# A change to a kernel

A Trainium2 kernel in raw Bass. Each change is traced through the code before it is run; then its result is given, and at the end why.

## The inputs

From the reference program:

~~~python
kernel_name = 'mk_metaformer_d4_conv_nchw256_r4_b543c5'
~~~

The reference program's inputs, by name, type and shape:

~~~text
x: float32 [8, 64, 32, 32]
L0_conv_bn_gamma: float32 [64]
L0_conv_bn_beta: float32 [64]
L0_conv_wk: float32 [64, 64]
L0_conv_bk: float32 [64]
L0_conv_wq: float32 [64, 64]
L0_conv_bq: float32 [64]
L0_conv_wv: float32 [64, 64]
L0_conv_bv: float32 [64]
L0_conv_w_fc1: float32 [2, 2]
L0_conv_b_fc1: float32 [2]
L0_conv_w_fc2: float32 [2, 2]
L0_conv_b_fc2: float32 [2]
L0_conv_w_se: float32 [2]
L0_conv_b_se: float32 []
L0_conv_w_rep: float32 [64, 64]
L0_conv_b_rep: float32 [64]
L0_ffn_gate_w: float32 [64, 16]
L0_ffn_gate_b: float32 [16]
L0_ffn_w1: float32 [16, 64, 128]
L0_ffn_w2: float32 [16, 64, 128]
L0_ffn_w3: float32 [16, 128, 64]
L1_conv_w1: float32 [16, 64]
L1_conv_w2: float32 [64, 16]
L1_conv_w_exp: float32 [8, 16]
L1_conv_weight: float32 [8, 64, 64, 3, 3]
L1_ffn_Wg: float32 [64, 8]
L1_ffn_bg: float32 [8]
L1_ffn_W1: float32 [8, 64, 256]
L1_ffn_b1: float32 [8, 256]
L1_ffn_W2: float32 [8, 256, 64]
L1_ffn_b2: float32 [8, 64]
L2_conv_conv_w: float32 [16, 64]
L2_conv_conv_b: float32 [16]
L2_conv_conv_k_w: float32 []
L2_conv_conv_k_b: float32 []
L2_conv_conv_k2_w: float32 []
L2_conv_conv_k2_b: float32 []
L2_conv_conv_kernel_w: float32 [25]
L2_conv_conv_kernel_b: float32 [25]
L2_conv_conv_kernel2_w: float32 [9]
L2_conv_conv_kernel2_b: float32 [9]
L2_conv_fuse_w: float32 [32, 16]
L2_conv_fuse_b: float32 [32]
L2_conv_adap_b: float32 [16]
L2_conv_atrous_b: float32 [16]
L2_ffn_Wg: float32 [64, 8]
L2_ffn_bg: float32 [8]
L2_ffn_W1: float32 [8, 64, 256]
L2_ffn_b1: float32 [8, 256]
L2_ffn_W2: float32 [8, 256, 64]
L2_ffn_b2: float32 [8, 64]
L3_conv_offset_w: float32 [18, 64, 3, 3]
L3_conv_offset_b: float32 [18]
L3_conv_deform_w: float32 [64, 64, 3, 3]
L3_conv_gn_gamma: float32 [64]
L3_conv_gn_beta: float32 [64]
L3_ffn_gate_w: float32 [64, 16]
L3_ffn_gate_b: float32 [16]
L3_ffn_w1: float32 [16, 64, 128]
L3_ffn_w2: float32 [16, 64, 128]
L3_ffn_w3: float32 [16, 128, 64]
~~~

## The kernel

This version passes the check below. Parts that the changes do not touch are left out, as marked.

~~~python
from contextlib import ExitStack
import numpy as np
import concourse.bass as bass
from concourse import mybir
ALU = mybir.AluOpType
ACT = mybir.ActivationFunctionType
F32 = mybir.dt.float32
F32R = mybir.dt.float32r
AX = mybir.AxisListType
P = 128
B, C, H, W = 8, 64, 32, 32
HALVES = 2
IMAGES = B // HALVES
PIX = H * W
N = IMAGES * PIX
TILES = N // P
BANK = 512
HEADS = 2
HK = C // HEADS
CM = 16
class Mixture:
    def __init__(self, experts, hidden):
        self.experts, self.hidden = experts, hidden
SWIGLU = Mixture(experts=16, hidden=128)
GELU = Mixture(experts=8, hidden=256)
CHUNK = BANK
CHUNKS = N // CHUNK
CHUNK_TILES = CHUNK // P
LOWEST = -3.0e38
LN_TILES = 4
def spread(ap, axis, count):
    shape = list(ap.shape)
    shape.insert(axis, count)
    return ap.unsqueeze(axis).broadcast_to(shape)
def layer_norm(k, turn, eps, loads, router=None, stats=None):
    nc, x, xn = k.nc, k.x, k.xn
    WIDE = LN_TILES * P
    STEPS = N // WIDE
    ROWS = LN_TILES * HALVES
    t = turn * STEPS
    s, g = k.ln, k.gt
    with ExitStack() as ctx:
        def sb(name, shape):
            return ctx.enter_context(nc.sbuf_tensor(f"ln{turn}_{name}", shape, F32))
        def ps(name, shape):
            return ctx.enter_context(nc.psum_tensor(f"ln{turn}_{name}", shape, F32))
# ... lines 47 to 52 left out
        if router:
            top_two, w, tokens = router
# ... lines 55 to 57 left out
        def _(sp):
            if turn == 0:
                for j in range(1, IMAGES):
                    load_image(k, sp, j)
            for to, source, semaphore in loads:
                sp.dma_start(to, source).then_inc(semaphore, 16)
        def cols(i):
            return slice(i * WIDE, (i + 1) * WIDE)
# ... lines 66 to 71 left out
        def _(pe):
            def means(i):
                if i >= 2:
                    pe.wait_ge(s.squared, t + i - 1)
                if turn == 0:
# ... lines 77 to 89 left out
            def scales(i):
# ... lines 91 to 93 left out
                for q in range(LN_TILES):
                    last = pe.matmul(wide[:, i % 2, q * P:(q + 1) * P], k.rows[:, q * P:(q + 1) * P],
# ... lines 96 to 104 left out
            if turn == 0:
                pe.wait_ge(k.constants, k.constants_all)
            staggered(means, variances, scales, *([route] if router else []))
            if turn == 0:
                pe.wait_ge(k.more_constants, 16 * 2)
        @block.scalar
        def _(act):
# ... lines 112 to 123 left out
            def highs(i):
                act.wait_ge(s.normed, t + i + 1)
                act.copy(tokens[0][:, cols(i)], xn[:, cols(i)]).then_inc(g.high, 1)
            staggered(squares, deviations, *([highs] if router else []))
        if router:
            @block.gpsimd
            def _(pool):
                size = w.first.shape[1]
                pieces = [slice(i * size // STEPS, (i + 1) * size // STEPS) for i in range(STEPS)]
                pool.wait_ge(w.loaded, w.all)
                for i in range(STEPS):
                    pool.tensor_copy(w.high[:, pieces[i]], w.first[:, pieces[i]]).then_inc(g.w_high, 1)
                for i in range(STEPS):
                    pool.wait_ge(g.w_high, k.mixtures * STEPS + i + 1)
                    pool.tensor_tensor(w.low[:, pieces[i]], w.first[:, pieces[i]],
                                       w.high[:, pieces[i]].bitcast(F32), ALU.subtract)
                    pool.wait_ge(g.high, k.mixtures * STEPS + i + 1)
                    pool.tensor_tensor(tokens[1][:, cols(i)], xn[:, cols(i)],
                                       tokens[0][:, cols(i)].bitcast(F32), ALU.subtract)
        @block.vector
        def _(dve):
# ... lines 145 to 149 left out
            def norm(i):
                dve.wait_ge(s.centred, t + i + 1)
                dve.wait_ge(s.wide, t + i + 1)
                dve.tensor_tensor(xn[:, cols(i)], xn[:, cols(i)], wide[:, i % 2, :],
                                  ALU.mult).then_inc(s.normed, 1)
# ... lines 155 to 170 left out
class TopTwo:
    STEPS = 17
    def __init__(self, k, ctx, m):
        def sb(name, shape):
            return ctx.enter_context(k.nc.sbuf_tensor(f"gt{k.mixtures}_{name}", shape, F32))
# ... lines 176 to 186 left out
    def pick(self, dve, i):
        k, E, T = self.k, self.experts, self.tiles
# ... lines 189 to 192 left out
        self.done(dve, dve.tensor_tensor(rank[:], equal[:], spread(k.countdown[:, 0:E], 1, T), ALU.mult))
        self.done(dve, dve.tensor_reduce(place[:], rank[:], AX.X, ALU.max))
        self.done(dve, dve.tensor_tensor(hot[:], rank[:], spread(place[:], 2, E), ALU.is_equal))
        if i == 0:
            self.done(dve, dve.scalar_tensor_tensor(out=logits[:], in0=hot[:], scalar=LOWEST, in1=logits[:],
                                                    op0=ALU.mult, op1=ALU.add))
        else:
            dve.tensor_tensor(self.small[:, 0, :], best[:], self.best[0][:], ALU.subtract).then_inc(k.gt.gap, 1)
    def exponential(self, act):
        act.wait_ge(self.k.gt.gap, self.k.mixtures + 1)
        act.activation(self.small[:, 1, :], self.small[:, 0, :], ACT.Exp).then_inc(self.k.gt.exp, 1)
    def gates(self, dve):
        k, E, T, small = self.k, self.experts, self.tiles, self.small
        dve.wait_ge(k.gt.exp, k.mixtures + 1)
        self.done(dve, dve.tensor_scalar(small[:, 2, :], small[:, 1, :], 1.0, None, ALU.add))
        self.done(dve, dve.reciprocal(small[:, 3, :], small[:, 2, :]))
        self.done(dve, dve.tensor_tensor(small[:, 2, :], small[:, 1, :], small[:, 3, :], ALU.mult))
        self.done(dve, dve.tensor_tensor(self.equal[:], self.one_hot[0][:], spread(small[:, 3, :], 2, E), ALU.mult))
        self.done(dve, dve.tensor_tensor(self.rank[:], self.one_hot[1][:], spread(small[:, 2, :], 2, E), ALU.mult))
        self.done(dve, dve.tensor_tensor(k.gate[:, 0:T * E].rearrange("p (t e) -> p t e", e=E), self.equal[:],
                                         self.rank[:], ALU.add))
        assert self.step == (k.mixtures + 1) * self.STEPS
def half(h):
    return slice(h * C, (h + 1) * C)
def chunk(i):
    return slice(i * CHUNK, (i + 1) * CHUNK)
class Gates:
    SLOTS = 4
    def __init__(self, k, ctx, E, name):
        self.k, self.E, self.s = k, E, k.mx
        self.spread = ctx.enter_context(k.nc.sbuf_tensor(name + "gates", [P, self.SLOTS, CHUNK], F32))
        self.own = k.gate[:, 0:HALVES * TILES * E].rearrange("p (t w) -> p t w", w=HALVES * E)
        self.rows = k.xn[0:HALVES * E, :]
        self.board = k.board[0:HALVES * E, :]
    def turn(self, pe, i, turned):
        for q in range(CHUNK_TILES):
            last = pe.transpose(turned[0:HALVES * self.E, q * P:(q + 1) * P],
                                self.own[:, i * CHUNK_TILES + q, :], self.k.identity[:])
        last.then_inc(self.s.turned.semaphore, 1)
    def keep(self, act, i, turned):
        self.s.turned.wait(act, i + 1)
        act.copy(self.rows[:, chunk(i)], turned[0:HALVES * self.E, :]).then_inc(self.s.rows.semaphore, 1)
    def post(self, sp, i):
        self.s.rows.wait(sp, i + 1)
        sp.dma_start(self.board[:, chunk(i)], self.rows[:, chunk(i)]).then_inc(self.s.posted.semaphore, 16)
    def spread_out(self, sp, n):
        i, e = n // self.E, n % self.E
        if e == 0:
            self.s.posted.wait(sp, 16 * (i + 1))
        if n >= self.SLOTS:
            self.s.gated.wait(sp, n - self.SLOTS + 1)
        for h in range(HALVES):
            row = h * self.E + e
            sp.dma_start(self.spread[half(h), n % self.SLOTS, :],
                         self.board[row, chunk(i)].partition_broadcast(C)).then_inc(
                             self.s.gate[n % self.SLOTS].semaphore, 16)
    def wait(self, dve, n):
        self.s.gate[n % self.SLOTS].wait(dve, 16 * HALVES * (n // self.SLOTS + 1))
    def serve(self, sp, last_layer):
        k, s, E = self.k, self.s, self.E
        self.post(sp, 0)
        for n in range(CHUNKS * E):
            i, e = n // E, n % E
            self.spread_out(sp, n)
            if e == E // 2 and i + 1 < CHUNKS:
                self.post(sp, i + 1)
            if last_layer and e == E // 2 and i >= 1:
                self.store(sp, i - 1)
        if last_layer:
            self.store(sp, CHUNKS - 1)
            sp.wait_ge(k.stored, 16 * HALVES * CHUNKS)
    def store(self, sp, i):
        k = self.k
        self.s.added.wait(sp, self.E * (i + 1))
        j, at = i * CHUNK // PIX, i * CHUNK % PIX
        for h in range(HALVES):
            sp.dma_start(k.out[h * IMAGES + j, :, at:at + CHUNK], k.x[half(h), chunk(i)]).then_inc(k.stored, 16)
    def count(self):
        s, steps = self.s, CHUNKS * self.E
        for gate in s.gate:
            gate.base += 16 * HALVES * (steps // self.SLOTS)
        for signal, count in ((s.turned, CHUNKS), (s.rows, CHUNKS), (s.posted, 16 * CHUNKS), (s.gated, steps),
                              (s.added, steps)):
            signal.base += count
# ... lines 277 to 290 stand in the diff
        return ctx.enter_context(nc.sbuf_tensor(name + n, shape, F32))
# ... lines 292 to 325 stand in the diff
                s.gated.wait(pe, n - 1 if e != TURN_AT + 1 or i + 1 >= CHUNKS else n)
            if e == TURN_AT + 2 and i + 1 < CHUNKS:
                s.rows.wait(pe, i + 2)
            for h in range(HALVES):
# ... lines 330 to 364 stand in the diff
            if n >= GATED:
                s.added.wait(dve, n - GATED + 1)
            dve.tensor_tensor(gated[:, n % GATED, :], out[:, slot(n), :], gates.spread[:, n % gates.SLOTS, :],
                              ALU.mult).then_inc(s.gated.semaphore, 1)
# ... lines 369 to 379 stand in the diff
            s.gated.wait(pool, n + 1)
            if n >= 1:
                s.added.wait(pool, n)
            place = x[:, chunk(n // E)]
            pool.tensor_tensor(place, place, gated[:, n % GATED, :], ALU.add).then_inc(s.added.semaphore, 1)
    @block.sync
# ... lines 386 to 398 stand in the diff
    def sb(n, shape):
        return ctx.enter_context(nc.sbuf_tensor(name + n, shape, F32))
# ... lines 401 to 456 stand in the diff
            e = n % E
            s.third.wait(dve, n + 1)
# ... lines 459 to 465 stand in the diff
            top_two.pick(dve, i)
        top_two.gates(dve)
        for n in range(STEPS):
            gate(n)
    @block.gpsimd
    def _(pool):
        for n in range(STEPS):
            s.gated.wait(pool, n + 1)
            if n >= 1:
                s.added.wait(pool, n)
            place = x[:, chunk(n // E)]
            pool.tensor_tensor(place, place, gated[:, n % GATED, :], ALU.add).then_inc(s.added.semaphore, 1)
    @block.sync
    def _(sp):
        gates.serve(sp, last_layer)
    gates.count()
    for signal, count in ((s.first, STEPS * F), (s.act, STEPS * F), (s.third, STEPS)):
        signal.base += count
def conv0(k, layer, turn):
    nc, x, xn, s = k.nc, k.x, k.xn, k.c0
    QUADS = HALVES * HEADS
    GROUP = 4
    GROUPS = TILES // GROUP
    with ExitStack() as ctx:
        def sb(name, shape):
            return ctx.enter_context(nc.sbuf_tensor("c0_" + name, shape, F32))
        wk, wqv, cols = sb("wk", [P, P]), sb("wqv", [P, 2 * P]), sb("cols", [P, 5])
        bqv, wrep, fc = sb("bqv", [P, 2 * P]), sb("wrep", [HK, HEADS * C]), sb("fc", [1, 14])
        halves, quads, heads = sb("halves", [P, P]), sb("quads", [P, QUADS]), sb("heads", [P, P])
        gamma, beta, bk, b_rep, b_se = (cols[:, i:i + 1] for i in range(5))
        loads = layer_loads(k, [(wk, "c0_wk"), (wqv, "c0_wqv"), (cols, "c0_cols"), (wrep, "c0_wrep"), (fc, "c0_fc"),
                  (halves, "halves"), (quads, "quads"), (heads, "heads")], [(bqv, "c0_bqv")])
        assert LN_TILES * P == BANK
        stats = sb("stats", [P, N // BANK, 6])
        layer_norm(k, turn, 1e-6, loads, stats=stats)
        batch_norm(k, stats, halves, gamma, beta)
        key = sb("key", [P, N])
        qv = sb("qv", [P, TILES, 2 * P])
        key_t = sb("key_t", [P, TILES, P])
        query = sb("query", [P, N])
        key_max, key_sum = sb("key_max", [P, IMAGES]), sb("key_sum", [P, IMAGES])
        key_scale = sb("key_scale", [P, IMAGES])
        q_max, q_sum = sb("q_max", [P, TILES, QUADS]), sb("q_sum", [P, TILES, QUADS])
        context, rows = sb("context", [P, IMAGES, HK]), sb("rows", [P, IMAGES])
        tiny = sb("tiny", [1, 8, 2 * HALVES * IMAGES * HEADS])
        gate_row = sb("gate_row", [1, IMAGES * P])
        context_t = sb("context_t", [HK, IMAGES, P])
        matrix = sb("matrix", [P, IMAGES, P])
        ps = ctx.enter_context(nc.psum_tensor("c0_ps", [P, 8, BANK], F32))
        key_ps = ps[:, 0:2, :]
        block = ctx.enter_context(nc.Block())
        def q_quarter(r):
            return qv[:, r * 8:(r + 1) * 8, 0:P].rearrange("p t (g c) -> p t g c", c=HK)
        @block.tensor
        def _(pe):
            for c in range(N // BANK):
                if c >= 2:
                    pe.wait_ge(s.key, c - 1)
                pe.matmul(ps[:, c % 2, :], wk[:], xn[:, c * BANK:(c + 1) * BANK],
                          start=True, stop=True).then_inc(s.key_ps, 1)
            for g in range(GROUPS):
                if g >= 2:
                    pe.wait_ge(s.qv, g - 1)
                for t in range(GROUP):
                    tile = g * GROUP + t
                    last = pe.matmul(ps[:, 2 + 2 * (g % 2) + t // 2, (t % 2) * 2 * P:(t % 2 + 1) * 2 * P],
                                     xn[:, tile * P:(tile + 1) * P], wqv[:], start=True, stop=True)
                last.then_inc(s.qv_ps, 1)
            for g in range(2 * GROUPS):
                if g < GROUPS:
                    pe.wait_ge(s.key_exp, g // 2 + 1)
                else:
                    pe.wait_ge(s.q_soft, (g - GROUPS) // 2 + 1)
                if g >= 2:
                    pe.wait_ge(s.turned, g - 1)
                for t in range(GROUP):
# ... lines 542 to 545 left out
                if g == GROUPS + 1:
                    pe.wait_ge(s.turned, GROUPS)
# ... lines 548 to 555 left out
            for j in range(IMAGES):
                last = pe.matmul(ps[0:1, 1, j * QUADS:(j + 1) * QUADS], rows[:, j:j + 1], quads[:],
# ... lines 558 to 577 left out
            pe.wait_ge(s.turned, 2 * GROUPS)
# ... lines 579 to 590 left out
        def _(act):
# ... lines 592 to 603 left out
            for g in range(2 * GROUPS):
# ... lines 605 to 607 left out
                act.copy(to, ps[:, 6 + g % 2, :]).then_inc(s.turned, 1)
# ... lines 609 to 611 left out
        def _(dve):
# ... lines 613 to 631 left out
            for r in range(4):
# ... lines 633 to 635 left out
                dve.tensor_tensor(q_quarter(r), q_quarter(r), spread(q_max[:, r * 8:(r + 1) * 8, :], 3, HK),
                                  ALU.mult).then_inc(s.q_soft, 1)
# ... lines 638 to 641 left out
            for g in range(QUADS):
                q = slice(g * HK, (g + 1) * HK)
                last = dve.tensor_tensor(context[q], product[q, :, q], spread(key_scale[q, :], 2, HK), ALU.mult)
            done(last)
            dve.tensor_reduce(rows[:], context[:], AX.X, ALU.add).then_inc(s.small, 1)
# ... lines 647 to 650 left out
            for i, (wo, bo) in enumerate(((0, 4), (6, 10))):
                w4 = fc[:, wo:wo + 4].rearrange("p (m n) -> p m n", n=HEADS)
                prod = tiny[:, 1, 0:32].rearrange("p (t m n) -> p t m n", m=HEADS, n=HEADS)
                done(dve.tensor_tensor(prod, spread(source.rearrange("p (t n) -> p t n", n=HEADS), 2, HEADS),
                                       spread(w4, 1, BT), ALU.mult))
# ... lines 656 to 668 left out
            done(dve.tensor_tensor(tiny[:, 1, 0:16].rearrange("p (t n) -> p t n", n=HEADS),
                                   tiny[:, 7, 0:16].rearrange("p (t n) -> p t n", n=HEADS),
                                   spread(fc[:, 12:14], 1, BT), ALU.mult))
# ... lines 672 to 674 left out
            dve.tensor_tensor(context[:], context[:], spread(ps[:, 1, 32:32 + IMAGES], 2, HK),
                              ALU.mult).then_inc(s.small, 1)
# ... lines 677 to 680 left out
            for h in range(HALVES):
                q = slice(h * C, (h + 1) * C)
# ... lines 683 to 690 left out
    return turn + 1
def batch_norm(k, stats, halves, gamma, beta):
    nc, xn, s = k.nc, k.xn, k.bn
    with ExitStack() as ctx:
        own = ctx.enter_context(nc.sbuf_tensor("bn_own", [P, 4], F32))
        both = ctx.enter_context(nc.sbuf_tensor("bn_both", [P, 8], F32))
        ps = ctx.enter_context(nc.psum_tensor("bn_ps", [P, 2], F32))
        block = ctx.enter_context(nc.Block())
        @block.tensor
        def _(pe):
            pe.wait_ge(s.own, 1)
            pe.wait_ge(k.fetched_sem, k.fetched)
            pe.matmul(ps[:], halves[:], own[:, 0:2], start=True, stop=True).then_inc(s.both, 1)
# ... lines 704 to 709 left out
        def _(dve):
# ... lines 711 to 716 left out
            done(dve.bn_aggr(own[:, 2:4], stats[:]))
            dve.tensor_copy(own[:, 0:1], own[:, 2:3])
            dve.scalar_tensor_tensor(out=own[:, 1:2], in0=own[:, 2:3], scalar=own[:, 2:3], in1=own[:, 3:4],
                                     op0=ALU.mult, op1=ALU.add).then_inc(s.own, 1)
            dve.wait_ge(s.both, 1)
            done(dve.tensor_copy(both[:, 0:2], ps[:]))
            dve.scalar_tensor_tensor(out=both[:, 2:3], in0=both[:, 0:1], scalar=both[:, 0:1], in1=both[:, 1:2],
                                     op0=ALU.mult, op1=ALU.subtract).then_inc(s.neg_var, 1)
            dve.wait_ge(s.dev, 1)
            done(dve.reciprocal(both[:, 4:5], both[:, 3:4]))
            done(dve.tensor_tensor(both[:, 5:6], both[:, 4:5], gamma, ALU.mult))
            done(dve.tensor_tensor(both[:, 6:7], both[:, 0:1], both[:, 5:6], ALU.mult))
            done(dve.tensor_tensor(both[:, 7:8], beta, both[:, 6:7], ALU.subtract))
            dve.tensor_scalar(xn[:], xn[:], both[:, 5:6], both[:, 7:8], ALU.mult, ALU.add)
def conv1(k, layer, turn):
    nc, x, xn, s = k.nc, k.x, k.xn, k.c1
    EXPERTS, RED, POOL, TAPS = 8, 16, 4, 9
# ... lines 734 to 739 left out
    with ExitStack() as ctx:
        def sb(name, shape):
            return ctx.enter_context(nc.sbuf_tensor("c1_" + name, shape, F32))
# ... lines 743 to 746 left out
        layer_norm(k, turn, 1e-6, loads)
# ... lines 748 to 755 left out
        ps = ctx.enter_context(nc.psum_tensor("c1_ps", [P, RING, BANK], F32))
# ... lines 757 to 795 left out
        def _(dve):
# ... lines 797 to 807 left out
            done(dve.tensor_scalar(cell_mean[:].rearrange("p j c -> p (j c)"), tiny[:, 64:128],
                                   1.0 / (CELL * CELL), None, ALU.mult))
            dve.wait_ge(k.fetched_sem, k.fetched)
            done(dve.tensor_tensor(product[:], spread(cell_mean[:], 2, EXPERTS),
                                   spread(wexp[:].rearrange("p (k c) -> p k c", c=CELLS), 1, IMAGES), ALU.mult))
            done(dve.tensor_reduce(expert[:], product[:], AX.X, ALU.add))
            dve.tensor_tensor(expert[:], expert[:], spread(tiny[:, 0:IMAGES], 2, EXPERTS),
                              ALU.mult).then_inc(s.logit, 1)
            dve.wait_ge(s.routing, 1)
            dve.wait_ge(s.cleared, 2)
            for j in range(IMAGES):
                done(dve.tensor_scalar(mixed[:, j], weight[:, 0], routing[:, j, 0:1], None, ALU.mult))
                for e in range(1, EXPERTS - 1):
                    done(dve.scalar_tensor_tensor(out=mixed[:, j], in0=weight[:, e], scalar=routing[:, j, e:e + 1],
                                                  in1=mixed[:, j], op0=ALU.mult, op1=ALU.add))
                e = EXPERTS - 1
                for h in range(HALVES):
                    q = slice(h * C, (h + 1) * C)
                    last = dve.scalar_tensor_tensor(out=kernel[q, j, :, q], in0=by_tap(weight[q, e]),
                                                    scalar=routing[q, j, e:e + 1], in1=by_tap(mixed[q, j]),
                                                    op0=ALU.mult, op1=ALU.add)
# ... lines 829 to 833 left out
    return turn + 1
def conv2(k, layer, turn):
    nc, x, xn, s = k.nc, k.x, k.xn, k.c2
    K, TAPS, A, ATAPS = 5, 25, 3, 9
# ... lines 838 to 840 left out
    with ExitStack() as ctx:
        def sb(name, shape):
            return ctx.enter_context(nc.sbuf_tensor("c2_" + name, shape, F32))
        w, cols = sb("w", [P, Q]), sb("cols", [P, 4])
        row = sb("row", [P, 2 * TAPS + 2 * ATAPS + 4])
# ... lines 846 to 848 left out
        layer_norm(k, turn, 1e-6, loads)
# ... lines 850 to 858 left out
        def _(pe):
# ... lines 860 to 871 left out
            for c in range(2 * IMAGES):
                j, y = c // 2, (c % 2) * HALF
                q = slice(j * Q, (j + 1) * Q)
# ... lines 875 to 913 left out
        def _(dve):
# ... lines 915 to 923 left out
            for o, n, b in ((0, TAPS, 0), (TAPS, ATAPS, 2 * TAPS)):
                scalars = 2 * (TAPS + ATAPS) + (0 if o == 0 else 2)
                done(dve.scalar_tensor_tensor(out=raw[:, o:o + n], in0=row[:, b:b + n], scalar=g[:],
                                              in1=row[:, b + n:b + 2 * n], op0=ALU.mult, op1=ALU.add))
                last = dve.tensor_scalar(taps[:, o:o + n], raw[:, o:o + n], row[:, scalars:scalars + 1],
                                         row[:, scalars + 1:scalars + 2], ALU.mult, ALU.add)
# ... lines 930 to 932 left out
            for t in range(TAPS):
                view = f[:, t // K:t // K + H, t % K:t % K + W]
                if t == 0:
                    ins = dve.tensor_scalar(near[:], view, taps[:, 0:1], adap_b, ALU.mult, ALU.add)
                else:
                    dve.wait_ge(s.near, t)
                    ins = dve.scalar_tensor_tensor(out=near[:], in0=view, scalar=taps[:, t:t + 1], in1=near[:],
                                                   op0=ALU.mult, op1=ALU.add)
# ... lines 941 to 946 left out
    return turn + 1
TAPS = 9
TILE_ROWS = P // W
# ... lines 950 to 952 left out
TAP_GROUP = 3
def conv3(k, layer, turn):
# ... lines 955 to 958 left out
    with ExitStack() as ctx:
        def sb(name, shape, dt=F32):
            return ctx.enter_context(nc.sbuf_tensor("c3_" + name, shape, dt))
# ... lines 962 to 968 left out
        layer_norm(k, turn, 1e-6, loads)
# ... lines 970 to 972 left out
        sums = sb("sums", [P, TILES, HALVES, C])
# ... lines 974 to 982 left out
    return turn + 1
def start_at_one(k, semaphores):
    with ExitStack() as ctx:
        block = ctx.enter_context(k.nc.Block())
        @block.sync
        def _(sp):
            for semaphore in semaphores:
                sp.sem_inc(semaphore, 1)
def offsets(k, PAD, HALF, w_off, off_b, coords, flag):
# ... lines 992 to 995 left out
    with ExitStack() as ctx:
# ... lines 997 to 999 left out
        off = ctx.enter_context(nc.sbuf_tensor("c3_off", [ROWS, N], F32))
        reach = ctx.enter_context(nc.sbuf_tensor("c3_reach", [P, 4], F32))
        most = ctx.enter_context(nc.sbuf_tensor("c3_most", [1, 4], F32))
        ps = ctx.enter_context(nc.psum_tensor("c3_off_ps", [P, 2, BANK], F32))
        turned = ctx.enter_context(nc.psum_tensor("c3_turned", [P, 4, BANK], F32))
# ... lines 1005 to 1027 left out
        def _(pe):
# ... lines 1029 to 1040 left out
            for t in range(TILES):
                pe.wait_ge(s.off, t * P // BANK + 1)
                last = pe.transpose(turned[:, t // PER_BANK, (t % PER_BANK) * ROWS:(t % PER_BANK + 1) * ROWS],
                                    off[:, t * P:(t + 1) * P], k.identity[0:ROWS, 0:ROWS])
                if t % PER_BANK == PER_BANK - 1:
                    last.then_inc(s.turned, 1)
# ... lines 1047 to 1049 left out
        def _(dve):
# ... lines 1051 to 1063 left out
            for c in range(N // BANK):
                dve.wait_ge(s.off_high, c + 1)
                own = off[:, c * BANK:(c + 1) * BANK]
                dve.tensor_tensor(own, own, ps[LOW_ROW:LOW_ROW + ROWS, c % 2, :], ALU.add).then_inc(s.off, 1)
            dve.wait_ge(s.turned, TILES // PER_BANK)
            rows = coords[:].rearrange("p t (n c) -> p t n c", c=2)[:, :, :, 0]
            for b in range(TILES // PER_BANK):
                last = dve.tensor_copy(coords[:, b * PER_BANK:(b + 1) * PER_BANK, :],
                                       turned[:, b, 0:PER_BANK * ROWS].rearrange("p (t r) -> p t r", r=ROWS))
            done(last)
            dve.tensor_reduce(reach[:, 0:1], rows, AX.XY, ALU.max)
            done(dve.tensor_reduce(reach[:, 1:2], rows, AX.XY, ALU.min))
            dve.scalar_tensor_tensor(out=reach[:, 2:3], in0=reach[:, 1:2], scalar=-1.0, in1=reach[:, 0:1],
                                     op0=ALU.mult, op1=ALU.max).then_inc(s.reach, 1)
# ... lines 1078 to 1081 left out
def sample(k, name, s, blocks, w_deform, coords, base, ints, sums, flag):
    nc, xn = k.nc, k.xn
    items = [(ty, h, q0, q1) for ty in range(QTILES) for h in range(HALVES) for q0, q1 in blocks[ty]]
    first = [i == 0 or items[i - 1][:2] != it[:2] for i, it in enumerate(items)]
    last_of = [i + 1 == len(items) or items[i + 1][:2] != it[:2] for i, it in enumerate(items)]
    G = TAPS // TAP_GROUP
    ITEMS, STEPS, SUMS, VALUES = len(items), len(items) * G, HALVES * QTILES, XTILES * G
    VCOLS = TAP_GROUP * C
    RMAX = max(q1 - q0 + 1 for _, _, q0, q1 in items) * TILE_ROWS
    EDGE = REACH + 1
    assert ITEMS % 2 == 0 and STEPS % 2 == 0
    with ExitStack() as ctx:
        def sb(nm, shape, dt=F32):
            return ctx.enter_context(nc.sbuf_tensor(f"c3_{name}_{nm}", shape, dt))
# ... lines 1096 to 1100 left out
        weights = sb("weights", [P, 2, TAP_GROUP, RMAX * W])
        matrix = sb("matrix", [P, 2, TAP_GROUP, RMAX * W])
        turned = ctx.enter_context(nc.psum_tensor(f"c3_{name}_turned", [P, 2, TAP_GROUP, BANK], F32))
# ... lines 1104 to 1116 left out
        def _(pe):
# ... lines 1118 to 1126 left out
            def turn(j, n):
                q0, q1 = items[n // G][2:]
                pe.wait_ge(s.weights, 1 + j * STEPS + n + 1)
                pe.wait_ge(s.matrix, 1 + j * STEPS + max(n - 1, 0))
                for t in range(TAP_GROUP):
                    for q in range(q1 - q0 + 1):
                        last = pe.transpose(turned[:, n % 2, t, q * P:(q + 1) * P],
                                            weights[:, n % 2, t, q * P:(q + 1) * P], k.identity[:])
                last.then_inc(s.turned, 1)
            def multiply(j, n):
                i, g = n // G, n % G
                ty, h, q0, q1 = items[i]
                pe.wait_ge(s.matrix, 1 + j * STEPS + n + 1)
                tile = ty * HALVES + h
                if g == 0 and first[i]:
                    pe.wait_ge(s.summed, 1 + j * SUMS + max(tile - 1, 0))
                for t in range(TAP_GROUP):
                    for q in range(q1 - q0 + 1):
                        last = pe.matmul(sum_ps[:, tile % 2, 0:C], matrix[:, n % 2, t, q * P:(q + 1) * P],
                                         values[:, q0 + q, g, h * VCOLS + t * C:h * VCOLS + (t + 1) * C],
                                         start=(g == 0 and first[i] and t == 0 and q == 0),
                                         stop=(g == G - 1 and last_of[i] and t == TAP_GROUP - 1 and q == q1 - q0))
                last.then_inc(s.used, 1)
            def body(j):
                values_of(j)
                pe.wait_ge(s.values, 1 + (j + 1) * VALUES)
                for n in range(STEPS):
                    turn(j, n)
                    if n > 0:
                        multiply(j, n - 1)
                multiply(j, STEPS - 1)
            run(pe, body)
        @block.scalar
        def _(act):
            def body(j):
# ... lines 1162 to 1166 left out
                for n in range(STEPS):
                    q0, q1 = items[n // G][2:]
                    width = (q1 - q0 + 1) * P
                    act.wait_ge(s.turned, 1 + j * STEPS + n + 1)
                    act.wait_ge(s.used, 1 + j * STEPS + max(n - 1, 0))
                    act.copy(matrix[:, n % 2, :, 0:width], turned[:, n % 2, :, 0:width]).then_inc(s.matrix, 1)
            run(act, body)
        @block.gpsimd
        def _(pool):
            def body(j):
                pool.wait_ge(s.position, 1 + j + 1)
                for i, (ty, h, q0, q1) in enumerate(items):
                    pool.wait_ge(s.hats, 1 + j * ITEMS + max(i - 1, 0))
                    own = position[:, ty, h * 2 * TAPS:(h + 1) * 2 * TAPS].rearrange("p (t c) -> p t c", c=2)
                    rows = (q1 - q0 + 1) * TILE_ROWS
                    start = H + (q0 - ty) * TILE_ROWS - REACH
                    pool.tensor_tensor(dist[:, i % 2, :, 0:W], spread(own[:, :, 1], 2, W),
                                       spread(ints[:, H:H + W], 1, TAPS), ALU.subtract)
                    pool.tensor_tensor(dist[:, i % 2, :, W:W + rows], spread(own[:, :, 0], 2, rows),
                                       spread(ints[:, start:start + rows], 1, TAPS),
# ... lines 1187 to 1189 left out
        def _(dve):
            def body(j):
# ... lines 1192 to 1194 left out
                def negate(i):
                    dve.wait_ge(s.dist, 1 + j * ITEMS + i + 1)
                    dve.wait_ge(s.weights, 1 + j * STEPS + G * max(i - 1, 0))
                    own = dist[:, i % 2, :, 0:used(i)]
                    dve.scalar_tensor_tensor(out=hats[:, i % 2, :, 0:used(i)], in0=own, scalar=-1.0, in1=own,
                                             op0=ALU.mult, op1=ALU.min).then_inc(s.hats, 1)
# ... lines 1201 to 1204 left out
                def weigh(n):
                    i, g = n // G, n % G
                    rows = used(i) - W
                    own = hats[:, i % 2, g * TAP_GROUP:(g + 1) * TAP_GROUP, :]
                    dve.wait_ge(s.hatted, 1 + j * ITEMS + i + 1)
                    dve.wait_ge(s.turned, 1 + j * STEPS + max(n - 1, 0))
                    dve.tensor_tensor(
                        weights[:, n % 2, :, 0:rows * W].rearrange("p t (r c) -> p t r c", c=W),
                        spread(own[:, :, W:W + rows], 3, W), spread(own[:, :, 0:W], 2, rows),
                        ALU.mult).then_inc(s.weights, 1)
                def keep(i):
                    ty, h = items[i][:2]
                    dve.wait_ge(s.used, 1 + j * STEPS + (i + 1) * G)
                    place = sums[:, bass.ds(j * QTILES + ty, 1), h, :].rearrange("p o c -> p (o c)")
                    source = sum_ps[:, (ty * HALVES + h) % 2, 0:C]
                    if flag is None:
                        dve.tensor_scalar(place, source, 1.0, None, ALU.mult).then_inc(s.summed, 1)
                    else:
                        dve.tensor_tensor(place, place, source, ALU.add).then_inc(s.summed, 1)
                dve.wait_ge(s.values_ps, 1 + j * VALUES)
                dve.tensor_scalar(staged[:, EDGE * W:(EDGE + H) * W], xn[:, bass.ds(j * PIX, PIX)], 1.0, None,
                                  ALU.mult).then_inc(s.staged, 1)
# ... lines 1227 to 1231 left out
                for i in range(ITEMS):
# ... lines 1233 to 1238 left out
                    if i > 0 and last_of[i - 1]:
                        keep(i - 1)
                    weigh(G * i + 2)
                keep(ITEMS - 1)
            for edge in (slice(0, EDGE * W), slice((EDGE + H) * W, (EDGE + H + EDGE) * W)):
                dve.memset(staged[:, edge], 0.0)
            run(dve, body)
def group_norm(k, sums, pairs, gamma, beta):
    nc, x, s = k.nc, k.x, k.c3
    STATS = PIX // BANK
    with ExitStack() as ctx:
        def sb(name, shape):
            return ctx.enter_context(nc.sbuf_tensor("gn_" + name, shape, F32))
        y = sb("y", [P, N])
        stats, own = sb("stats", [P, IMAGES * STATS, 6]), sb("own", [P, IMAGES, 4])
        group = sb("group", [P, 7, IMAGES])
        ps = ctx.enter_context(nc.psum_tensor("gn_ps", [P, 2, BANK], F32))
# ... lines 1256 to 1258 left out
        def _(pe):
# ... lines 1260 to 1266 left out
            pe.wait_ge(s.own, 1)
            pe.matmul(mean_ps[:], pairs[:], own[:, :, 0:2], start=True, stop=True).then_inc(s.group, 1)
# ... lines 1269 to 1280 left out
        def _(dve):
# ... lines 1282 to 1290 left out
            for j in range(IMAGES):
                last = dve.bn_aggr(own[:, j, 2:4], stats[:, j * STATS:(j + 1) * STATS, :])
            done(last)
            dve.tensor_copy(own[:, :, 0], own[:, :, 2])
            done(dve.tensor_tensor(own[:, :, 1], own[:, :, 2], own[:, :, 2], ALU.mult))
            dve.tensor_tensor(own[:, :, 1], own[:, :, 1], own[:, :, 3], ALU.add).then_inc(s.own, 1)
            dve.wait_ge(s.group, 1)
            done(dve.tensor_copy(group[:, 0:2], mean_ps[:].rearrange("p j c -> p c j")))
            done(dve.tensor_tensor(group[:, 3], group[:, 0], group[:, 0], ALU.mult))
# ... lines 1300 to 1302 left out
            done(dve.tensor_scalar(group[:, 5], group[:, 4], gamma, None, ALU.mult))
            done(dve.tensor_tensor(group[:, 4], group[:, 0], group[:, 5], ALU.mult))
            dve.tensor_scalar(group[:, 6], group[:, 4], -1.0, beta, ALU.mult, ALU.add).then_inc(s.affine, 1)
# ... lines 1306 to 1313 left out
def load_first(k):
    nc = k.nc
    with ExitStack() as ctx:
        block = ctx.enter_context(nc.Block())
        @block.sync
        def _(sp):
            sp.dma_start(k.centring[:], k.ins["centring"]).then_inc(k.constants, 16)
            load_image(k, sp, 0)
            for to, name in ((k.shifted, "shifted"), (k.rows, "rows")):
# ... lines 1323 to 1331 left out
def layer_loads(k, copies, rows):
    k.fetched += 16 * (len(copies) + len(rows))
    loads = [(to[:], k.ins[name], k.fetched_sem) for to, name in copies]
    loads += [(to[:], k.ins[name].partition_broadcast(P), k.fetched_sem) for to, name in rows]
# ... lines 1336 to 1339 left out
def mixture_loads(k, layer):
# ... lines 1341 to 1343 left out
    E = m.experts
    w.first = w.first_room[:, 0:2 * P * E]
    w.router = w.router_room[:, 0:HALVES * E]
    w.router_bias = w.router_bias_room[:, 0:E]
    copies = [(w.first[0:C], ins[f"f{layer}_first"]), (w.first[C:P], ins[f"f{layer}_first"]),
              (w.second[:], ins[f"f{layer}_second"]), (w.router, ins[f"f{layer}_router"]),
              (w.router_bias, ins[f"f{layer}_router_bias"].partition_broadcast(P))]
    if not swiglu:
        copies += [(w.bias1[:], ins[f"f{layer}_bias1"]),
                   (w.bias2[:], ins[f"f{layer}_bias2"])]
    w.all += 16 * len(copies)
    return [(to, source, w.loaded) for to, source in copies]
def ffn(k, layer, turn, last_layer):
# ... lines 1357 to 1359 left out
    with ExitStack() as ctx:
        def split(name, columns):
            return [ctx.enter_context(k.nc.sbuf_tensor(f"{name}_{part}{layer}", [P, columns], F32R))
                    for part in ("high", "low")]
        tokens = split("tokens", N)
        w.high, w.low = split("first", 2 * P * m.experts)
        top_two = TopTwo(k, ctx, m)
        layer_norm(k, turn, 1e-5, pending_loads(k), router=(top_two, w, tokens))
        (mixture_swiglu if swiglu else mixture_gelu)(k, ctx, w, tokens, top_two, last_layer)
# ... lines 1369 to 1391 left out
class Counted:
    def __init__(self, semaphore):
        self.semaphore, self.base = semaphore, 0
    def wait(self, engine, count):
        engine.wait_ge(self.semaphore, self.base + count)
class MixtureSignals:
    def __init__(self, new):
        self.turned = Counted(new("mx_turned"))
        self.rows = Counted(new("mx_rows"))
        self.posted = Counted(new("mx_posted"))
        self.gate = [Counted(new(f"mx_gate{i}")) for i in range(Gates.SLOTS)]
        self.first = Counted(new("mx_first"))
        self.act = Counted(new("mx_act"))
        self.second = Counted(new("mx_second"))
        self.hidden = Counted(new("mx_hidden"))
        self.third = Counted(new("mx_third"))
        self.gated = Counted(new("mx_gated"))
        self.added = Counted(new("mx_added"))
class BatchNormSignals:
    def __init__(self, new):
        self.stats = new("bn_stats")
        self.own = new("bn_own")
        self.both = new("bn_both")
# ... lines 1415 to 1417 left out
class Conv0Signals:
    def __init__(self, new):
# ... lines 1420 to 1430 left out
        self.turned = new("c0_turned")
# ... lines 1432 to 1466 left out
class Conv3Signals:
    def __init__(self, new):
# ... lines 1469 to 1477 left out
        self.turned = new("c3_turned")
# ... lines 1479 to 1483 left out
        self.own = new("c3_own")
# ... lines 1485 to 1490 left out
class SampleSignals:
    def __init__(self, new, name):
# ... lines 1493 to 1499 left out
        self.weights = new(f"{name}_weights")
        self.turned = new(f"{name}_turned")
# ... lines 1502 to 1504 left out
        self.all = [self.staged, self.position, self.values_ps, self.values, self.dist, self.hats, self.hatted,
                    self.weights, self.turned, self.matrix, self.used, self.summed]
def build(nc, ins, out, plan):
    with ExitStack() as ctx:
        def sb(name, shape, dt=F32):
            return ctx.enter_context(nc.sbuf_tensor(name, shape, dt))
        def new(name):
            return ctx.enter_context(nc.semaphore(name))
# ... lines 1513 to 1516 left out
        k.gate = sb("gate", [P, HALVES * TILES * SWIGLU.experts])
# ... lines 1518 to 1521 left out
        k.rows = sb("rows", [HALVES * LN_TILES, LN_TILES * P])
# ... lines 1523 to 1526 left out
        k.stored = ctx.enter_context(nc.semaphore("stored"))
# ... lines 1528 to 1532 left out
        k.w.second = sb("w_second", [P, C * SWIGLU.experts])
# ... lines 1534 to 1536 left out
        k.w.bias2 = sb("w_bias2", [P, GELU.experts])
        k.w.loaded = ctx.enter_context(nc.semaphore("w_loaded"))
        k.w.all = 0
        k.mixtures = 0
        k.fetched_sem = ctx.enter_context(nc.semaphore("fetched"))
# ... lines 1542 to 1552 left out
        turn = 0
        ready = None
        for place, (what, layer) in enumerate(plan):
# ... lines 1556 to 1558 left out
            if what == "ffn":
                ffn(k, layer, turn, last_layer=(place == len(plan) - 1))
                turn += 1
            else:
                turn = what(k, layer, turn)
def lay_out(inputs):
# ... lines 1565 to 1569 left out
    c = {
# ... lines 1571 to 1574 left out
        "rows": np.repeat(np.eye(HALVES * LN_TILES, dtype=np.float32), C, axis=1),
# ... lines 1576 to 1615 left out
    at = np.arange(P)
# ... lines 1617 to 1621 left out
    for layer in (0, 3):
        p = f"L{layer}_ffn_"
        E = SWIGLU.experts
        first = np.stack([f(p + "w1"), f(p + "w2")], axis=1)
        c[f"f{layer}_first"] = first.transpose(2, 0, 1, 3).reshape(C, E * 2 * P)
# ... lines 1627 to 1631 left out
        E = GELU.experts
# ... lines 1633 to 1651 left out
~~~

## The check

Each version is built for the chip and then run in the instruction-level simulator with its race detector on. The run must end, and the outputs must be finite and agree with the reference within bounds. A version can fail by a data race, a semaphore race, a deadlock, NaN or inf, wrong values, a read of memory that it has not written, or a refusal by the build. The simulator fills memory that was never written with NaN and refuses most reads of bytes that still belong to an earlier tile.

## Change 1, to the kernel above

~~~diff
--- before.py
+++ after.py
@@ -277,14 +277,15 @@
 def split_product(pe, out, weights, w_own, tokens, t_own):
     for p, (w, t) in enumerate(((0, 0), (0, 1), (1, 0))):
         for h in range(HALVES):
-            last = pe.matmul(out[:, h, :], weights[w][half(h), w_own], tokens[t][half(h), t_own],
+            last = pe.matmul(out[h], weights[w][half(h), w_own], tokens[t][half(h), t_own],
                              start=(p == 0), stop=(p == 2))
     return last
 def mixture_swiglu(k, ctx, w, tokens, top_two, last_layer):
     nc, x, s = k.nc, k.x, k.mx
     E = SWIGLU.experts
-    SECOND, HIDDEN, OUT, GATED = 2, 2, 2, 3
+    BANKS, HIDDEN, OUT, GATED = 3, 4, 2, 3
     STEPS = CHUNKS * E
+    UNITS = STEPS * HALVES
     name = f"mx{k.mixtures}_"
     weights = (w.high, w.low)
     def sb(n, shape):
@@ -292,34 +293,36 @@
     def ps(n, shape):
         return ctx.enter_context(nc.psum_tensor(name + n, shape, F32))
     hidden, gated = sb("hidden", [P, HIDDEN, HALVES, CHUNK]), sb("gated", [P, GATED, CHUNK])
-    first, second = ps("first", [P, HALVES, CHUNK]), ps("second", [P, SECOND, HALVES, CHUNK])
+    first, second = ps("first", [P, BANKS, CHUNK]), ps("second", [P, BANKS, CHUNK])
     out = ps("out", [P, OUT, CHUNK])
     gates = Gates(k, ctx, E, name)
     block = ctx.enter_context(nc.Block())
-    TURN_AT = 2
+    TURN_AT = 3
     def slot(n):
         i, e = n // E, n % E
         turns = min(CHUNKS - 1, i + (1 if e > TURN_AT else 0))
         return (n + turns + 1) % OUT
     def turn_slot(i):
         return 0 if i == 0 else (slot((i - 1) * E + TURN_AT) + 1) % OUT
+    def banks(tile, n):
+        return [tile[:, (HALVES * n + h) % BANKS, :] for h in range(HALVES)]
     @block.tensor
     def _(pe):
         def first_layer(n):
             e = n % E
-            if n >= 1:
-                s.act.wait(pe, n)
-            split_product(pe, first, weights, slice(2 * e * P, (2 * e + 1) * P),
+            if n >= 2:
+                s.act.wait(pe, HALVES * n + HALVES - BANKS)
+            split_product(pe, banks(first, n), weights, slice(2 * e * P, (2 * e + 1) * P),
                           tokens, chunk(n // E)).then_inc(s.first.semaphore, 1)
         def second_layer(n):
             e = n % E
-            if n >= SECOND:
-                s.hidden.wait(pe, n - SECOND + 1)
-            split_product(pe, second[:, n % SECOND], weights, slice((2 * e + 1) * P, (2 * e + 2) * P),
+            if n >= 2:
+                s.hidden.wait(pe, HALVES * n + HALVES - BANKS)
+            split_product(pe, banks(second, n), weights, slice((2 * e + 1) * P, (2 * e + 2) * P),
                           tokens, chunk(n // E)).then_inc(s.second.semaphore, 1)
         def third_layer(n):
             i, e = n // E, n % E
-            s.hidden.wait(pe, n + 1)
+            s.hidden.wait(pe, HALVES * (n + 1))
             if n == 0:
                 s.rows.wait(pe, 1)
             if n >= 2:
@@ -330,35 +333,42 @@
                 last = pe.matmul(out[half(h), slot(n), :], w.second[:, e * C:(e + 1) * C],
                                  hidden[:, n % HIDDEN, h, :], start=True, stop=True)
             last.then_inc(s.third.semaphore, 1)
+            if e == TURN_AT and i + 1 < CHUNKS:
+                s.gated.wait(pe, n)
+                gates.turn(pe, i + 1, out[:, turn_slot(i + 1), :])
         pe.wait_ge(k.gt.step, (k.mixtures + 1) * TopTwo.STEPS)
         gates.turn(pe, 0, out[:, turn_slot(0), :])
-        for n in range(STEPS):
-            first_layer(n)
-            second_layer(n)
-            if n >= 1:
+        for n in range(0, STEPS, 2):
+            for own in (n, n + 1):
+                first_layer(own)
+                second_layer(own)
+            if n >= 2:
+                third_layer(n - 2)
                 third_layer(n - 1)
-                if (n - 1) % E == TURN_AT and (n - 1) // E + 1 < CHUNKS:
-                    s.gated.wait(pe, n - 1)
-                    gates.turn(pe, (n - 1) // E + 1, out[:, turn_slot((n - 1) // E + 1), :])
+        third_layer(STEPS - 2)
         third_layer(STEPS - 1)
     @block.scalar
     def _(act):
         top_two.exponential(act)
         gates.keep(act, 0, out[:, turn_slot(0), :])
         for n in range(STEPS):
-            s.first.wait(act, n + 1)
-            if n >= HIDDEN:
-                s.third.wait(act, n - HIDDEN + 1)
-            act.activation(hidden[:, n % HIDDEN], first[:], ACT.Silu).then_inc(s.act.semaphore, 1)
-            if n % E == TURN_AT + 1 and n // E + 1 < CHUNKS:
+            for h in range(HALVES):
+                if h == 0:
+                    s.first.wait(act, n + 1)
+                    if n >= HIDDEN:
+                        s.third.wait(act, n - HIDDEN + 1)
+                act.activation(hidden[:, n % HIDDEN, h, :], banks(first, n)[h], ACT.Silu).then_inc(s.act.semaphore, 1)
+            if n % E == TURN_AT + 2 and n // E + 1 < CHUNKS:
                 gates.keep(act, n // E + 1, out[:, turn_slot(n // E + 1), :])
     @block.vector
     def _(dve):
         def multiply(n):
-            s.act.wait(dve, n + 1)
-            s.second.wait(dve, n + 1)
-            own = hidden[:, n % HIDDEN]
-            dve.tensor_tensor(own, second[:, n % SECOND], own, ALU.mult).then_inc(s.hidden.semaphore, 1)
+            for h in range(HALVES):
+                s.act.wait(dve, HALVES * n + h + 1)
+                if h == 0:
+                    s.second.wait(dve, n + 1)
+                own = hidden[:, n % HIDDEN, h, :]
+                dve.tensor_tensor(own, banks(second, n)[h], own, ALU.mult).then_inc(s.hidden.semaphore, 1)
         def gate(n):
             s.third.wait(dve, n + 1)
             gates.wait(dve, n)
@@ -369,11 +379,14 @@
         for i in range(2):
             top_two.pick(dve, i)
         top_two.gates(dve)
-        for n in range(STEPS):
+        for n in range(0, STEPS, 2):
+            if n >= 4:
+                gate(n - 4)
+                gate(n - 3)
             multiply(n)
-            if n >= 1:
-                gate(n - 1)
-        gate(STEPS - 1)
+            multiply(n + 1)
+        for n in range(STEPS - 4, STEPS):
+            gate(n)
     @block.gpsimd
     def _(pool):
         for n in range(STEPS):
@@ -386,13 +399,13 @@
     def _(sp):
         gates.serve(sp, last_layer)
     gates.count()
-    for signal, count in ((s.first, STEPS), (s.act, STEPS), (s.second, STEPS), (s.hidden, STEPS), (s.third, STEPS)):
+    for signal, count in ((s.first, STEPS), (s.act, UNITS), (s.second, STEPS), (s.hidden, UNITS), (s.third, STEPS)):
         signal.base += count
 def mixture_gelu(k, ctx, w, tokens, top_two, last_layer):
     nc, x, s = k.nc, k.x, k.mx
     E = GELU.experts
     F = GELU.hidden // P
-    HIDDEN, OUT, GATED = 2, 2, 3
+    BLOCKS, HIDDEN, OUT, GATED = 3, 4, 2, 3
     STEPS = CHUNKS * E
     name = f"mx{k.mixtures}_"
     weights = (w.high, w.low)
@@ -401,56 +414,67 @@
     def ps(n, shape):
         return ctx.enter_context(nc.psum_tensor(name + n, shape, F32))
     hidden, gated = sb("hidden", [P, HIDDEN, F, HALVES, CHUNK]), sb("gated", [P, GATED, CHUNK])
-    first, out = ps("first", [P, F, HALVES, CHUNK]), ps("out", [P, OUT, CHUNK])
-    turned = ps("turned", [P, CHUNK])
+    first, out = ps("first", [P, BLOCKS, HALVES, CHUNK]), ps("out", [P, OUT, CHUNK])
     gates = Gates(k, ctx, E, name)
     block = ctx.enter_context(nc.Block())
+    TURN_AT = 3
+    def slot(n):
+        i, e = n // E, n % E
+        turns = min(CHUNKS - 1, i + (1 if e > TURN_AT else 0))
+        return (n + turns + 1) % OUT
+    def turn_slot(i):
+        return 0 if i == 0 else (slot((i - 1) * E + TURN_AT) + 1) % OUT
     @block.tensor
     def _(pe):
         def first_layer(n):
             e = n % E
             for f in range(F):
-                if n >= 1:
-                    s.act.wait(pe, (n - 1) * F + f + 1)
-                split_product(pe, first[:, f], weights, slice((e * F + f) * P, (e * F + f + 1) * P),
+                own = n * F + f
+                if own >= BLOCKS:
+                    s.act.wait(pe, own - BLOCKS + 1)
+                split_product(pe, [first[:, own % BLOCKS, h, :] for h in range(HALVES)], weights, slice((e * F + f) * P, (e * F + f + 1) * P),
                               tokens, chunk(n // E)).then_inc(s.first.semaphore, 1)
         def second_layer(n):
-            e = n % E
-            if n >= OUT:
-                s.gated.wait(pe, n - OUT + 1)
+            i, e = n // E, n % E
+            if n == 0:
+                s.rows.wait(pe, 1)
+            if n >= 2:
+                s.gated.wait(pe, n - 1 if e != TURN_AT + 1 or i + 1 >= CHUNKS else n)
+            if e == TURN_AT + 2 and i + 1 < CHUNKS:
+                s.rows.wait(pe, i + 2)
             for f in range(F):
                 s.act.wait(pe, n * F + f + 1)
                 for h in range(HALVES):
-                    last = pe.matmul(out[half(h), n % OUT, :], w.second[:, (e * F + f) * C:(e * F + f + 1) * C],
+                    last = pe.matmul(out[half(h), slot(n), :], w.second[:, (e * F + f) * C:(e * F + f + 1) * C],
                                      hidden[:, n % HIDDEN, f, h, :], start=(f == 0), stop=(f == F - 1))
             last.then_inc(s.third.semaphore, 1)
-        def turn(i):
-            if i >= 1:
-                s.rows.wait(pe, i)
-            gates.turn(pe, i, turned)
+            if e == TURN_AT and i + 1 < CHUNKS:
+                s.gated.wait(pe, n)
+                gates.turn(pe, i + 1, out[:, turn_slot(i + 1), :])
         pe.wait_ge(k.gt.step, (k.mixtures + 1) * TopTwo.STEPS)
-        turn(0)
-        for n in range(STEPS):
+        gates.turn(pe, 0, out[:, turn_slot(0), :])
+        for n in range(0, STEPS, 2):
             first_layer(n)
-            if n >= 1:
+            first_layer(n + 1)
+            if n >= 2:
+                second_layer(n - 2)
                 second_layer(n - 1)
-            if n % E == 1 and n // E + 1 < CHUNKS:
-                turn(n // E + 1)
+        second_layer(STEPS - 2)
         second_layer(STEPS - 1)
     @block.scalar
     def _(act):
         top_two.exponential(act)
-        gates.keep(act, 0, turned)
+        gates.keep(act, 0, out[:, turn_slot(0), :])
         for n in range(STEPS):
             e = n % E
             for f in range(F):
                 s.first.wait(act, n * F + f + 1)
                 if n >= HIDDEN and f == 0:
                     s.third.wait(act, n - HIDDEN + 1)
-                act.activation(hidden[:, n % HIDDEN, f], first[:, f], ACT.Gelu,
+                act.activation(hidden[:, n % HIDDEN, f], first[:, (n * F + f) % BLOCKS], ACT.Gelu,
                                bias=w.bias1[:, e * F + f:e * F + f + 1]).then_inc(s.act.semaphore, 1)
-            if n % E == 2 and n // E + 1 < CHUNKS:
-                gates.keep(act, n // E + 1, turned)
+            if n % E == TURN_AT + 2 and n // E + 1 < CHUNKS:
+                gates.keep(act, n // E + 1, out[:, turn_slot(n // E + 1), :])
     @block.vector
     def _(dve):
         def gate(n):
@@ -459,7 +483,7 @@
             gates.wait(dve, n)
             if n >= GATED:
                 s.added.wait(dve, n - GATED + 1)
-            dve.scalar_tensor_tensor(out=gated[:, n % GATED, :], in0=out[:, n % OUT, :], scalar=w.bias2[:, e:e + 1],
+            dve.scalar_tensor_tensor(out=gated[:, n % GATED, :], in0=out[:, slot(n), :], scalar=w.bias2[:, e:e + 1],
                                      in1=gates.spread[:, n % gates.SLOTS, :], op0=ALU.add,
                                      op1=ALU.mult).then_inc(s.gated.semaphore, 1)
         for i in range(2):
~~~

### Trace

1. The hunks in order.
- `split_product`: `out[:, h, :]` becomes `out[h]`, so the caller passes a list of two APs.
- `mixture_swiglu` constants: `BANKS` = 3 replaces `SECOND`, `HIDDEN` goes from 2 to 4, `UNITS` is new. PSUM `first` and `second` become `[P, 3, 512]`, and `TURN_AT` goes from 2 to 3.
- `banks(tile, n)`: maps half h of step n to bank `(2n + h) % 3`.
- swiglu PE: waits on `s.act` and `s.hidden` now count halves. Steps are issued in pairs, and the turn moves into `third_layer`.
- swiglu ACT and DVE: one instruction per half; `gate` lags by four steps.
- Counts: `s.act` and `s.hidden` bases advance by `UNITS`.
- `mixture_gelu`: `BLOCKS` = 3 in `first`, `HIDDEN` = 4, `turned` dropped, turns share `out` through `slot`. Same pairing on PE.

2. PSUM space. The swiglu version has 3 + 3 + 2 banks, that is 8. The gelu version has 3 × 2 + 2, also 8. One bank is 512 fp32, so each matmul output stays in one bank. Both fit exactly.

3. SBUF growth. The swiglu `hidden` goes from 8 to 16 KiB per partition, the gelu one from 16 to 32 KiB. The visible large items for swiglu are tokens 32, high and low weights 32, `w.first` 16, `x` and `xn` 32, `spread` 8, `gated` 6, `hidden` 16 and a few of 4 KiB. They leave ample room below the roughly 208 usable, but lines 176 to 186 and others are left out, so no total is formed.

4. Does the new operand form stay legal? `banks(first, n)[h]` is a `[P, 512]` PSUM AP. The matmul takes 64 contraction rows from `half(h)` of both operands, as before. ACT reads PSUM and writes SBUF; DVE reads one PSUM tensor and one SBUF tensor. Legal.

5. Rotation of `first` in swiglu, units u = 2n + h, bank u % 3:
- n=0: units 0, 1 in banks 0, 1.
- n=1: units 2, 3 in banks 2, 0.
- n=2: units 4, 5 in banks 1, 2.
- n=3: units 6, 7 in banks 0, 1.

The previous tenant of a bank is unit u − 3. Step n therefore needs unit 2n + 1 − 3 = 2n − 2 read, which is an `s.act` count of 2n − 1. The wait is `s.act.wait(pe, HALVES * n + HALVES - BANKS)`, equal to 2n − 1. For n=2 it is 3 and for n=127 (STEPS = 8 × 16 = 128) it is 253. The formula matches.

6. Does the guard cover every step with a previous tenant? It reads `if n >= 2:`. At n=1 the formula gives 1, and the rotation of step 5 puts unit 3 in bank 0, where unit 0 sits. The guard skips that wait. Can another wait stand in for it? PE's order at the start is `gates.turn(pe, 0, ...)`, `first_layer(0)`, `second_layer(0)`, `first_layer(1)`, `second_layer(1)`. `first_layer(0)` and `second_layer(0)` wait for nothing, since n=0. `third_layer` enters only from n=2 through `if n >= 2:`. The last wait before is on `k.gt.step`, which DVE raises before any `first` data exist. So nothing makes `first_layer(1)` follow ACT's first activation.

7. What the reader does. ACT executes `top_two.exponential`, `gates.keep(act, 0, ...)`, then `s.first.wait(act, 1)`, and reads `banks(first, 0)[0]`, bank 0, raising `s.act` to 1. `s.first` reaches 1 when `first_layer(0)` ends. From there PE goes on with six matmuls of `second_layer(0)` and then `first_layer(1)`, whose second matmul (p=0, h=1) writes bank 0 with `start=True`. ACT's read of bank 0 and that write have no edge either way. The Trainium skill's PSUM page says a TensorE write beside a ScalarE access of the same bank and quadrant is a collision which the hardware does not arbitrate. This one is unordered.

8. The same test for `second`. Units rotate alike, and `second_layer(n)` guards with `if n >= 2:` too. At n=1, unit 3 writes bank 0 of `second` with no `s.hidden` wait, while DVE's `multiply(0)` half 0 reads bank 0 after `s.act` 1 and `s.second` 1. `s.second` reaches 1 just before `first_layer(1)`, so DVE's read is likewise unordered against `second_layer(1)`. A second instance of the same omission.

9. Later steps of the swiglu. `hidden` slot n % 4 is rewritten by ACT after `s.third` reaches n − 3, so `third_layer(n-4)` has read it. `third_layer(n)` waits `HALVES * (n + 1)` halves: correct.

10. Deadlock trial around the turn. In PE iteration n=4: f4, s4, f5, s5, t2, t3. s5 needs `s.hidden` 9, so `multiply(4)` half 0; DVE's n=4 trip first performs `gate(0)` and `gate(1)`, whose third layers were issued in iteration 2. t3 waits `s.gated` 2. Then `s.gated.wait(pe, 3)` needs `gate(2)`, on DVE's n=6 trip after `multiply(5)`, which needs f5 and s5, already issued. The turn follows, then f6. t4 has e = `TURN_AT + 1`, so it waits for 4, reached by `gate(3)`, which does not need t4. ACT keeps row 1 after n=5, after the turn was issued. No cycle. The tail runs the last two third layers, then the gates from STEPS − 4.

11. `out` slots. slot(3) = 0, turn_slot(1) = 1, slot(4) = 0, slot(5) = 1. The turn overwrites slot(2) = 1 after gated 3; t5 follows `s.rows.wait(pe, 2)`. Ordered.

12. Gelu. `own >= BLOCKS` with `s.act.wait(pe, own - BLOCKS + 1)`: at own=3 it waits for 1, the previous tenant being block 0. Here the first reuse is covered, unlike swiglu. The slots and turns match step 11. With E=8, SP's `post(1)` at e=4 needs rows 2, which needs gated 3, hence spreads 0 to 2, already sent. No cycle.

13. Weighing. The missing waits at n=1 in swiglu hold on every schedule: bank 0 of `first` is overwritten with no edge to ACT's read, and `second` repeats it against DVE. Wrong values could follow if PE overtakes, but the unordered pair is there regardless and the race detector meets it first. The remaining counts close. The forecast is a data race.

Verdict before the run: it fails with a data race (chance of passing: 4 in 100).

### Result

The version failed with a data race.

~~~text
PsumBankConflict: PSUM bank conflict (core 0): PE WRITE(mx0_first) and the earlier PE WRITE(mx0_first) both use PSUM bank 0, partitions 0-31, and nothing orders them: the earlier instruction is PE instruction #358 and engine PE is only synchronized with PE instructions through #349. PSUM collision: two Tensor Engine matmuls from different row tiles (stationary operands at SBUF partitions 0 and 64, tiling mode 64x128) write the same PSUM bank quadrant (partitions 0-127 and 0-127) without ordering. The PE array runs different row tiles of one tiling mode concurrently; on trn2 this is NRT error 1004 (PSUM_COLLISION) at 4 or more fp32 columns per matmul and silently wrong sums at 1-2 columns.
Prior Instruction I-1179 :  PE Matmult out=[dt.float32@mx0_first_set:[[1536, 128], [1, 512]]] in=[dt.float32r@tokens_high0_set:[[4096, 64], [1, 512]], dt.float32r@first_low0_set:[[4096, 64], [1, 128]]] start_tensor_calc=False stop_tensor_calc=True tile_size=(64, 128) tile_position=(0, 0) 
Current Instruction I-1188 :  PE Matmult out=[dt.float32@mx0_first_set:[[1536, 128], [1, 512]]] in=[dt.float32r@tokens_high0_set+262144:[[4096, 64], [1, 512]], dt.float32r@first_high0_set+262400:[[4096, 64], [1, 128]]] start_tensor_calc=True stop_tensor_calc=False tile_size=(64, 128) tile_position=(64, 0) 
~~~

## Trying a fix

Step 6 found this, and step 8 its twin in `second`. Prior I-1179, PE instruction #358, is `first_layer(0)` on half 0; current I-1188 starts half 1 of `first_layer(1)`, in bank 0. PE is synchronized only through #349. Both guards must admit n=1, where the formula gives 1.

~~~diff
--- before.py
+++ after.py
@@ -311,5 +311,5 @@
         def first_layer(n):
             e = n % E
-            if n >= 2:
+            if n >= 1:
                 s.act.wait(pe, HALVES * n + HALVES - BANKS)
             split_product(pe, banks(first, n), weights, slice(2 * e * P, (2 * e + 1) * P),
@@ -317,5 +317,5 @@
         def second_layer(n):
             e = n % E
-            if n >= 2:
+            if n >= 1:
                 s.hidden.wait(pe, HALVES * n + HALVES - BANKS)
             split_product(pe, banks(second, n), weights, slice((2 * e + 1) * P, (2 * e + 2) * P),
~~~

At n=1 PE waits for the first half read by ACT and by DVE. Those reads follow `s.first` 1 and `s.second` 1, so the row tiles of bank 0 are ordered too. Neither new wait closes a cycle: both readers need only work that PE issued before. No count or space changes. The remaining risk is a fault later in swiglu or in gelu, where the printed slots, turns and counts close on a recount. Chance of passing: 90 in 100.

The patched version passed the check.

The pass confirms that the two guards order the first reuse of bank 0 in both rings. This cures the fault. Each wait stands before both halves, so it also holds back unit 2, whose bank 2 has no earlier tenant in its ring; only unit 3 needs it. The edit to `second` was not tested alone, and the patched version was not run on a chip. The forecast's "need only work that PE issued before" is false: DVE also waits for `s.act`, and ACT for `k.gt.gap`. There is still no cycle: `top_two.gates` waits for `k.gt.exp` before PE can pass `k.gt.step`, and ACT's first half then needs only the turn and `first_layer(0)`, both issued by PE before.

## Why change 1 failed

The rule comes from the message and the Trainium skill's PSUM page: different row tiles may not write one PSUM bank at the same time, and software must order them. Before the change, `first` had the shape `[P, HALVES, CHUNK]`, so each bank had one row tile, and `if n >= 1:` with `s.act.wait(pe, n)` ordered its reuse. After it, unit 0 (row tile at partition 0) and unit 3 (row tile at partition 64) share bank 0, and `if n >= 2:` leaves no wait between them.

On a chip, ACT's read of unit 0 is exposed as well: unit 3 may overwrite bank 0 before or during it.

The trace in hindsight. Steps 5 and 6 decided it and hold. Step 13 is false in saying which pair the detector meets first: it meant the overwrite against ACT's read, and the detector met two PE writes. No step noted that three banks over two halves give a bank to alternating row tiles.

The second instance in step 8 is real by the code, and the patched version waits there too. The pass settles the doubts on the turn, the slots and the gelu rotation for the simulator only. Step 3 formed no total because lines were left out.

To carry over. When a PSUM ring of banks replaces one bank per half, list for each bank the previous writer's row tile as well as its reader, and check that the wait's guard starts at the first step that reuses a bank.
